# A change to a kernel

A Trainium2 kernel in raw Bass. Each change is traced through the code before it is run; then its result is given, and at the end why.

## The inputs

The reference program's inputs, by name, type and shape:

~~~text
x: float32 [4096, 256]
adj: bool [4096, 4096]
L0_gnn_masked_x: float32 [4096, 256]
L0_gnn_Wlq: float32 [256, 256]
L0_gnn_Wlk: float32 [256, 256]
L0_gnn_Wlv: float32 [256, 256]
L0_gnn_blv: float32 [256]
L0_gnn_Wgq: float32 [256, 256]
L0_gnn_Wgk: float32 [256, 256]
L0_gnn_Wgv: float32 [256, 256]
L0_gnn_bgv: float32 [256]
L0_gnn_Wes: float32 [256, 1]
L0_gnn_Wev: float32 [256, 256]
L0_gnn_bev: float32 [256]
L0_ffn_ln_g: float32 [256]
L0_ffn_ln_b: float32 [256]
L0_ffn_attn_w: float32 [256, 256]
L0_ffn_attn_b: float32 [256]
L0_ffn_gate_w: float32 [8, 256]
L0_ffn_fc1_w: float32 [8, 1024, 256]
L0_ffn_fc1_b: float32 [8, 1024]
L0_ffn_fc2_w: float32 [8, 256, 1024]
L0_ffn_fc2_b: float32 [8, 256]
L0_ffn_next_w: float32 [256, 256]
L0_ffn_next_b: float32 [256]
~~~

## The kernel

This version passes the check below. Parts that the changes do not touch are left out, as marked.

~~~python
import concourse.bass as bass
from concourse import mybir
from contextlib import ExitStack
fp32 = mybir.dt.float32
fp32r = mybir.dt.float32r
uint8 = mybir.dt.uint8
ALU = mybir.AluOpType
ACT = mybir.ActivationFunctionType
AX = mybir.AxisListType
N, D, E, HID = 4096, 256, 8, 1024
P = 128
KD = D // P
NT = N // P
CH = 512
TG = CH // P
NG = N // CH
# ... lines 17 to 31 left out
def wait(engine, semaphore, value):
    if isinstance(value, int) and value <= 0:
        return
    engine.wait_ge(semaphore, value)
# ... lines 36 to 42 left out
def gnn_moe_kernel(nc, x, mx, mxT, adj, wlqT, wlkT, wgkT, wgqT, wgv, bgv, wes, wlv, blv, wev, bev,
# ... lines 44 to 46 left out
    v_dram = scratch("v_scratch", (NT, P, 2 * D))
# ... lines 48 to 55 left out
    with ctx:
# ... lines 57 to 74 left out
        def sem(name):
            return ctx.enter_context(nc.semaphore(name))
        settled = {}
        def settle(engine):
            if engine.engine not in settled:
                settled[engine.engine] = sem(f"settled_{len(settled)}")
            engine.sem_inc(settled[engine.engine], 1)
# ... lines 82 to 90 left out
        lnT_lo = sb("lnT_lo", [P, KD, N], fp32r)
        slots_at = nc.sbuf_base
        SLOT = CH * 4
        rings_at = slots_at + SLOTS * SLOT
        scores = nc.alloc_sbuf_tensor_at("scores", [P, SLOTS, CH], fp32, offset=slots_at)
        rings = region(rings_at, nc.sbuf_usable_end)
        p_hi = rings("p_hi", [P, 3, CH], fp32r)
        p_all = rings("p_all", [P, 2, CH])
        p_lo = rings("p_lo", [P, 2, CH], fp32r)
        uT_at = rings_at + 7 * SLOT
        uT = rings("uT", [P, KD, CH])
        uT_low = nc.alloc_sbuf_tensor_at("uT_low", [P, KD, CH], fp32r, offset=uT_at)
        uT_high = rings("uT_high", [P, KD, CH], fp32r)
        top_keys = rings("top_keys", [P, CH])
        top_spread = rings("top_spread", [P, TG, P])
        early_end = rings_at + 7 * SLOT + 2 * 2 * SLOT + 2 * SLOT
        q_at = early_end
        q_raw = rings("q_raw", [P, 2, KD, CH])
        q_lo = nc.alloc_sbuf_tensor_at("q_lo", [P, 2, KD, CH], fp32r, offset=q_at)
        q_hi = rings("q_hi", [P, 2, KD, CH], fp32r)
        v_in = rings("v_in", [P, VRING, 2, 2 * D], fp32r)
        adj8 = rings("adj8", [P, 2, 4 * CH], uint8)
        bias = rings("bias", [P, 2, CH])
        mxt = rings("mxt", [P, D])
        dotted = rings("dotted", [P, 2, D])
        extras = rings("extras", [P, 2, 2, TG])
        extra_top = rings("extra_top", [P, 2, TG])
        top = rings("top", [P, 2, TG])
        extra_gap = rings("extra_gap", [P, 2, TG])
        extra_exp = rings("extra_exp", [P, 2, 2, TG])
        coefs = rings("coefs", [P, 6, TG])
        den, extra_sum, local_top = coefs[:, 3], coefs[:, 4], coefs[:, 5]
        TAIL = SLOTS - 9
        tail = region(slots_at + TAIL * SLOT, rings_at)
        w_all = nc.alloc_sbuf_tensor_at("w_all", [P, 4, KD, D], fp32, offset=slots_at + TAIL * SLOT)
        w_low = tail("w_low", [P, 4, KD, D], fp32r)
        w_high = tail("w_high", [P, 4, KD, D], fp32r)
        gv_b = tail("gv_b", [P, D])
        attc_b = tail("attc_b", [P, D])
        a = region(slots_at, slots_at + TAIL * SLOT)
        xg = a("xg", [P, 2, TG, D])
        lnf = a("lnf", [P, 2, TG, D])
        mg_raw_at = slots_at + 2 * 2 * TG * D * 4
        mg_lo = a("mg_lo", [P, 2, KD, CH], fp32r)
        mg_raw = nc.alloc_sbuf_tensor_at("mg_raw", [P, 2, KD, CH], fp32, offset=mg_raw_at)
        mg_hi = a("mg_hi", [P, 2, KD, CH], fp32r)
        wq_in = a("wq_in", [P, 2, KD, D])
        wgv_in = a("wgv_in", [P, KD, D])
        qw = a("qw", [P, KD, D])
        qw_hi = a("qw_hi", [P, KD, D], fp32r)
        qw_lo = a("qw_lo", [P, KD, D], fp32r)
        q_out = a("q_out", [P, KD, CH])
        st6 = a("st6", [P, TG, 6])
        mv = a("mv", [P, 2, TG, 2])
        veps = a("veps", [P, TG])
        mhalf = a("mhalf", [P, TG])
        rstd = a("rstd", [P, 2, TG])
        lng = a("lng", [P, KD])
        lnb = a("lnb", [P, KD])
        xsum = a("xsum", [P, KD, NG])
        xtotal = a("xtotal", [P, KD])
        xbar_c = a("xbar_c", [P, KD, P])
        lnb_c = a("lnb_c", [P, KD, P])
        ones = a("ones", [P, P])
        share = a("share", [P, P])
        blv_row = a("blv_row", [1, D])
        wlv0_b = a("wlv0_b", [P, D])
        a2 = region(rings_at, early_end)
        vst = a2("vst", [P, 2, TG, 2 * D], fp32r)
        pa = ExitStack()
        tr_ps = [ps(pa, f"tr_ps{k}") for k in range(KD)]
        q_ps = [ps(pa, f"q_ps{k}") for k in range(KD)]
        qw_ps = ps(pa, "qw_ps")
        gw_ps = ps(pa, "gw_ps")
        row_ps = ps(pa, "row_ps")
        attc_ps = ps(pa, "attc_ps")
        x_in = [sem(f"x_in{i}") for i in range(2)]
        mg_in = [sem(f"mg_in{i}") for i in range(2)]
        wq_loaded, wg_loaded, w_loaded, rows_loaded, wlv_loaded = (
            sem(n) for n in ("wq_loaded", "wg_loaded", "w_loaded", "rows_loaded", "wlv_loaded"))
# ... lines 171 to 178 stand in the diff
            sem(n) for n in ("qw_done", "qw_ready", "qwhi_ready", "qwlo_ready", "gw_done", "gw_ready"))
        xtotal_ready, xbar_ready, xbar_added, xbar_fixed, lnb_ready, rows_done, attc_done, attg_ready = (
            sem(n) for n in ("xtotal_ready", "xbar_ready", "xbar_added", "xbar_fixed", "lnb_ready", "rows_done",
# ... lines 182 to 187 stand in the diff
        mx_loaded, qhi_ready, qlo_ready = sem("mx_loaded"), sem("qhi_ready"), sem("qlo_ready")
        def load_queries(sp, n):
            sp.dma_start(q_raw[:, n % 2], q_dram[n]).then_inc(q_loaded[n % 2], 16)
        def load_adjacency(sp, g):
            sp.dma_start(adj8[:, g % 2], adj[g // (KT // 4), g % (KT // 4)]).then_inc(adj_in[g % 2], 16)
        def load_values(sp, i):
            sp.dma_start(v_in[:, i % VRING].bitcast(fp32),
                         v_dram[2 * i % KT:2 * i % KT + 2].rearrange("t p c -> p t c")).then_inc(v_loaded[i % VRING], 16)
        def load_masked_rows(sp, n, j):
            row = j // 2 * (N // 2) + n * RUN + j % 2 * P
            sp.dma_start(mxt[:, :], mx[row:row + P]).then_inc(mx_loaded, 16)
        def groups(eng, group):
            for g in range(2):
                group(g, g % 2)
            with eng.Fori(1, NG // 2 - 1) as h:
                for pp in range(2):
                    group(2 * h + pp, pp, h=h)
            for g in range(NG - 2, NG):
                group(g, g % 2)
        def is_group(g, *which):
            return isinstance(g, int) and g in which
        with nc.Block() as block:
            @block.sync
            def _(sp):
                def load_x(g, pp):
                    sp.dma_start(xg[:, pp], x[bass.ds(g * CH, CH)].rearrange("(t p) d -> p t d", p=P)).then_inc(x_in[pp], 16)
                def load_masked(g, pp):
                    for m in range(2):
                        sp.dma_start(mg_raw[:, pp, :, m * RUN:(m + 1) * RUN],
                                     mxT[:, bass.ds(m * (N // 2) + g * RUN, RUN)].rearrange("(k p) q -> p k q", p=P)).then_inc(mg_in[pp], 16)
                load_x(0, 0)
                for n, w in enumerate((wlqT, wlkT)):
                    sp.dma_start(wq_in[:, n], kblocks(w)).then_inc(wq_loaded, 16)
                load_masked(0, 0)
                load_x(1, 1)
                load_masked(1, 1)
                sp.dma_start(lng[:, :], ln_g).then_inc(rows_loaded, 16)
                sp.dma_start(lnb[:, :], ln_b).then_inc(rows_loaded, 16)
                for n, w in enumerate((wlv, wev, attn_wT, next_wT)):
                    sp.dma_start(w_all[:, n], kblocks(w)).then_inc(w_loaded, 16)
                sp.dma_start(wlv0_b[:, :], wlv[0].partition_broadcast(P)).then_inc(wlv_loaded, 16)
                sp.dma_start(blv_row[:, :], blv[None, :]).then_inc(wlv_loaded, 16)
                def group(g, pp, h=None):
                    if not is_group(g, NG - 2, NG - 1):
                        sp.wait_ge(ln_ready, g + 1)
                        settle(sp)
                        load_x(g + 2, pp)
                    if is_group(g, 0):
                        sp.wait_ge(qw_done, 1)
                        for n, w in enumerate((wgkT, wgqT)):
                            sp.dma_start(wq_in[:, n], kblocks(w)).then_inc(wg_loaded, 16)
                    if not is_group(g, NG - 2, NG - 1):
                        sp.wait_ge(q_done, 2 * g + 2)
                        settle(sp)
                        load_masked(g + 2, pp)
                    if is_group(g, NG - 2):
                        sp.dma_start(wgv_in[:, :, :], kblocks(wgv)).then_inc(wg_loaded, 16)
                        for dst, row in ((gv_b, bgv), (attc_b, attn_b), (wes_b, wes)):
                            sp.dma_start(dst[:, :], row.partition_broadcast(P)).then_inc(rows_loaded, 16)
                        load_adjacency(sp, 0)
                        load_adjacency(sp, 1)
                        sp.wait_ge(q_stored, 32 * (NG - 2))
# ... lines 250 to 258 stand in the diff
                        sp.dma_start(q_dram[bass.ds(g, 1), :, k, :].rearrange("t p q -> p (t q)"), q_out[:, k, :]).then_inc(q_stored, 16)
                groups(sp, group)
            @block.gpsimd
            def _(pool):
                nc.gpsimd.memset(mhalf[:, :], -0.5).then_inc(consts_ready, 1)
                nc.gpsimd.memset(ones[:, :], 1.0).then_inc(consts_ready, 1)
                nc.gpsimd.memset(share[:, :], 1.0 / N).then_inc(consts_ready, 1)
                nc.gpsimd.memset(ident[:, :], 0.0).then_inc(ident_ready, 1)
                pool.wait_ge(ident_ready, 1)
                nc.gpsimd.affine_select(out=ident[:, :], in_=ident[:, :], compare_op=ALU.not_equal, fill=1.0, base=0,
                                        pattern=[[-1, P]], channel_multiplier=1).then_inc(ident_ready, 1)
                pool.wait_ge(consts_ready, 3)
                def reciprocal_deviation(g, pp):
                    pool.wait_ge(mv_ready, 4 * g + 4)
                    settle(pool)
                    nc.gpsimd.tensor_scalar(veps[:, :], mv[:, pp, :, 1], EPS, 0.0, ALU.add, ALU.add).then_inc(veps_ready, 1)
                    pool.wait_ge(veps_ready, g + 1)
                    nc.gpsimd.tensor_tensor(out=rstd[:, pp, :], in0=veps[:, :], in1=mhalf[:, :], op=ALU.pow).then_inc(rstd_ready, 1)
                def low_masked(g, pp):
                    pool.wait_ge(mhi_ready, g + 1)
                    nc.gpsimd.tensor_tensor(out=mg_lo[:, pp, 0], in0=mg_raw[:, pp, 0], in1=mg_hi[:, pp, 0].bitcast(fp32),
                                            op=ALU.subtract).then_inc(mlo_0_ready, 1)
                def group(g, pp, h=None):
                    if not is_group(g, NG - 1):
                        reciprocal_deviation(g + 1, 1 - pp)
                        low_masked(g + 1, 1 - pp)
                    pool.wait_ge(vhi_ready, g + 1)
                    nc.gpsimd.tensor_tensor(out=vst[:, pp, :, D:2 * D], in0=lnf[:, pp],
                                            in1=vst[:, pp, :, 0:D].bitcast(fp32), op=ALU.subtract).then_inc(vlo_ready, 1)
                reciprocal_deviation(0, 0)
                low_masked(0, 0)
                groups(pool, group)
            @block.vector
            def _(dve):
                def moments(g, pp, h):
                    dve.wait_ge(x_in[pp], 16 * h + 16)
                    for j in range(TG):
                        nc.vector.bn_stats(st6[:, j], xg[:, pp, j]).then_inc(stats_done, 1)
                    dve.wait_ge(stats_done, 4 * g + 4)
                    settle(dve)
                    for j in range(TG):
                        nc.vector.bn_aggr(mv[:, pp, j], st6[:, j]).then_inc(mv_ready, 1)
                def low_masked(g, pp):
                    dve.wait_ge(mhi_ready, g + 1)
                    nc.vector.tensor_tensor(mg_lo[:, pp, 1], mg_raw[:, pp, 1], mg_hi[:, pp, 1].bitcast(fp32),
                                            ALU.subtract).then_inc(mlo_ready, 1)
                def group(g, pp, h=None):
                    h = g // 2 if h is None else h
                    dve.wait_ge(rstd_ready, g + 1)
                    for j in range(TG):
                        last = nc.vector.tensor_scalar(lnf[:, pp, j, 1:D], xg[:, pp, j, 1:D], mv[:, pp, j, 0:1], rstd[:, pp, j:j + 1],
                                                       ALU.subtract, ALU.mult)
                    last.then_inc(ln_ready, 1)
                    if not is_group(g, NG - 1):
                        moments(g + 1, 1 - pp, h + pp)
                    if is_group(g, 0):
                        dve.wait_ge(qwhi_ready, 1)
                        nc.vector.tensor_tensor(qw_lo[:, :, :], qw[:, :, :], qw_hi[:, :, :].bitcast(fp32),
                                                ALU.subtract).then_inc(qwlo_ready, 1)
                        low_masked(0, 0)
                    for k in range(KD):
                        dve.wait_ge(thi_ready, 2 * g + k + 1)
                        nc.vector.tensor_tensor(lnT_lo[:, k, bass.ds(g * CH, CH)], tr_ps[k][:, :],
                                                lnT_hi[:, k, bass.ds(g * CH, CH)].bitcast(fp32), ALU.subtract).then_inc(tlo_ready, 1)
                    if not is_group(g, NG - 1):
                        low_masked(g + 1, 1 - pp)
                nc.vector.memset(lnf[:, :, :, 0:1], 1.0).then_inc(ones_ready, 1)
                moments(0, 0, 0)
                dve.wait_ge(qw_done, 1)
                for m in range(KD):
                    nc.vector.tensor_scalar(qw[:, m], qw_ps[:, m * D:(m + 1) * D], qw_ps[:, m * D:m * D + 1], None,
                                            ALU.subtract).then_inc(qw_ready, 1)
                dve.wait_ge(ones_ready, 1)
                groups(dve, group)
                dve.wait_ge(w_loaded, 64)
                dve.wait_ge(wlv_loaded, 32)
                for k in range(KD):
                    nc.vector.tensor_tensor(w_all[:, WLV, k], w_all[:, WLV, k], wlv0_b[:, :], ALU.subtract).then_inc(wlv_ready, 1)
                dve.wait_ge(wlv_ready, 2)
                nc.vector.tensor_copy(w_all[0:1, WLV, 0, :], blv_row[:, :]).then_inc(wlv_ready, 1)
                dve.wait_ge(thi_ready, 2 * NG)
                nc.vector.tensor_reduce(xtotal[:, :], xsum[:, :, :], AX.X, ALU.add).then_inc(xtotal_ready, 1)
                dve.wait_ge(xtotal_ready, 1)
                dve.wait_ge(consts_ready, 3)
                for k in range(KD):
                    nc.vector.tensor_scalar(xbar_c[:, k], share[:, :], xtotal[:, k:k + 1], None, ALU.mult).then_inc(xbar_ready, 1)
                dve.wait_ge(rows_loaded, 16 * 5)
                dve.wait_ge(attc_done, 1)
                nc.vector.tensor_tensor(attc_b[:, :], attc_ps[:, 0:D], attc_b[:, :], ALU.add).then_inc(row_ready, 1)
                dve.wait_ge(xbar_added, 1)
                nc.vector.tensor_scalar(xbar_c[0:1, 0], gw_ps[0:1, 0:P], -1.0, 1.0, ALU.mult, ALU.add).then_inc(xbar_fixed, 1)
                dve.wait_ge(rows_done, 1)
                nc.vector.tensor_tensor(gv_b[:, :], row_ps[:, 0:D], gv_b[:, :], ALU.add).then_inc(row_ready, 1)
                nc.vector.tensor_copy(wg_b[:, :], row_ps[:, D:2 * D]).then_inc(row_ready, 1)
            @block.scalar
            def _(act):
                def high_masked(g, pp, h):
# ... lines 356 to 365 stand in the diff
                    for k in range(KD):
                        act.wait_ge(tr_done, 2 * g + k + 1)
                        nc.scalar.activation(lnT_hi[:, k, bass.ds(g * CH, CH)], tr_ps[k][:, :], ACT.Copy,
                                             accum_out=xsum[:, k, bass.ds(g, 1)]).then_inc(thi_ready, 1)
                    if not is_group(g, NG - 1):
                        high_masked(g + 1, 1 - pp, h + pp)
                    if is_group(g, 0):
                        act.wait_ge(rows_loaded, 16 * 2)
                        act.wait_ge(consts_ready, 3)
                        for k in range(KD):
                            nc.scalar.activation(lnb_c[:, k], ones[:, :], ACT.Copy, scale=lnb[:, k:k + 1]).then_inc(lnb_ready, 1)
                    if is_group(g, NG - 1):
                        act.wait_ge(q_loaded[0], 16)
                        nc.scalar.activation(q_hi[:, 0], q_raw[:, 0], ACT.Copy).then_inc(qhi_ready, 1)
                    wait(act, q_stored, 32 * g)
                    for k in range(KD):
                        act.wait_ge(q_done, 2 * g + k + 1)
                        nc.scalar.activation(q_out[:, k, :], q_ps[k][:, :], ACT.Copy).then_inc(q_copied, 1)
                    if is_group(g, 1):
                        act.wait_ge(w_loaded, 64)
                        act.wait_ge(attc_done, 1)
                        for k in range(KD):
                            nc.scalar.activation(w_all[:, WATT, k], w_all[:, WATT, k], ACT.Copy,
                                                 scale=lng[:, k:k + 1]).then_inc(attg_ready, 1)
                    if is_group(g, NG - 2):
                        act.wait_ge(gw_done, 1)
                        nc.scalar.activation(wq_in[:, 0], gw_ps[:, :].rearrange("p (k n) -> p k n", k=KD), ACT.Copy).then_inc(gw_ready, 1)
# ... lines 393 to 398 stand in the diff
                    for m in range(KD):
                        for k in range(KD):
                            last = nc.tensor.matmul(out[:, m * D:(m + 1) * D], wq_in[:, 0, k, m * P:(m + 1) * P], wq_in[:, 1, k, :],
                                                    start=k == 0, stop=k == KD - 1)
                    last.then_inc(done, 1)
                def group(g, pp, h=None):
                    def queries(m):
                        pe.wait_ge(mlo_ready, g + 1)
                        pe.wait_ge(mlo_0_ready, g + 1)
                        if m == 0:
                            wait(pe, q_copied, 2 * g)
                        ms = slice(m * P, (m + 1) * P)
                        split_product(nc, q_ps[m][:, :],
                                      [(qw_hi[:, k, ms], qw_lo[:, k, ms]) for k in range(KD)],
                                      [(mg_hi[:, pp, k], mg_lo[:, pp, k]) for k in range(KD)]).then_inc(q_done, 1)
                    if is_group(g, NG - 1):
                        queries(0)
                    pe.wait_ge(ln_ready, g + 1)
                    wait(pe, tlo_ready, 2 * g)
                    for k in range(KD):
                        for j in range(TG):
                            last = nc.tensor.transpose(tr_ps[k][:, j * P:(j + 1) * P], lnf[:, pp, j, k * P:(k + 1) * P], ident[:, :])
                        last.then_inc(tr_done, 1)
                    if is_group(g, 0):
                        pe.wait_ge(qwlo_ready, 1)
                    if not is_group(g, NG - 1):
                        queries(0)
                    queries(1)
                    if is_group(g, 1):
                        pe.wait_ge(lnb_ready, 2)
                        pe.wait_ge(w_loaded, 64)
                        for k in range(KD):
                            last = nc.tensor.matmul(attc_ps[:, 0:D], lnb_c[:, k], w_all[:, WATT, k], start=k == 0, stop=k == KD - 1)
                        last.then_inc(attc_done, 1)
                    if is_group(g, NG - 2):
                        pe.wait_ge(wg_loaded, 32)
                        fold(gw_ps, gw_done)
                pe.wait_ge(wq_loaded, 32)
                fold(qw_ps, qw_done)
                pe.wait_ge(ident_ready, 2)
                groups(pe, group)
                pe.wait_ge(xbar_ready, 2)
                pe.wait_ge(gw_ready, 1)
                for k in range(KD):
                    last = nc.tensor.matmul(gw_ps[:, 0:P], ones[:, :], xbar_c[:, k], start=k == 0, stop=k == KD - 1)
                last.then_inc(xbar_added, 1)
                pe.wait_ge(wg_loaded, 48)
                pe.wait_ge(xbar_fixed, 1)
                for n, w in enumerate((wgv_in, wq_in[:, 0])):
                    for k in range(KD):
                        last = nc.tensor.matmul(row_ps[:, n * D:(n + 1) * D], xbar_c[:, k], w[:, k, :],
                                                start=k == 0, stop=k == KD - 1)
                last.then_inc(rows_done, 1)
        pa.close()
        pb = ExitStack()
        s_ps = [ps(pb, f"s_ps{i}") for i in range(3)]
        u_ps = [ps(pb, f"u_ps{k}") for k in range(KD)]
        kept_ps = ps(pb, "kept_ps")
        mb_ps = ps(pb, "mb_ps")
        mt_ps = ps(pb, "mt_ps")
        score_done, bias_ready, masked, kept, centred = (
            sem(n) for n in ("score_done", "bias_ready", "masked", "kept", "centred"))
        phi_ready, pall_ready, plo_ready, pv_done = (sem(n) for n in ("phi_ready", "pall_ready", "plo_ready", "pv_done"))
        turned, local_ready, top_ready, spread_ready, spread_done = (
            sem(n) for n in ("turned", "local_ready", "top_ready", "spread_ready", "spread_done"))
        extra_dotted, extra_topped, gap_ready, extra_exped = (
            sem(n) for n in ("extra_dotted", "extra_topped", "gap_ready", "extra_exped"))
        u0_copied, u1_copied, uhigh_ready, ulow_ready, u_stored = (
            sem(n) for n in ("u0_copied", "u1_copied", "uhigh_ready", "ulow_ready", "u_stored"))
        sum_done, gsum_ready, den_ready, rden_ready, coef_ready, coef_stored = (
            sem(n) for n in ("sum_done", "gsum_ready", "den_ready", "rden_ready", "coef_ready", "coef_stored"))
        STEPS = TILES + LAG
        def ends_block(t):
            x = t - LAG
            return x // KT - 1 if x >= KT and x % KT == 0 else None
# ... lines 474 to 480 stand in the diff
                for r, row in enumerate((gv_b, attc_b)):
                    sp.dma_start(rows_dram[r], row[:, :]).then_inc(rows_stored, 16)
                sp.wait_ge(wlo_ready, 4)
                sp.dma_start(whi_dram, w_high[:, :, :, :].bitcast(fp32)).then_inc(w_stored, 16)
                sp.dma_start(wlo_dram, w_low[:, :, :, :].bitcast(fp32)).then_inc(w_stored, 16)
                for t in range(STEPS + 8):
                    n, k = divmod(t, KT)
                    if t % 4 == 0 and 2 <= t // 4 + 1 < TILES // 4:
                        sp.wait_ge(bias_ready, t)
                        load_adjacency(sp, t // 4 + 1)
                    i = (t - LAG + 4) // 2
                    if (t - LAG) % 2 == 0 and VRING <= i < TILES // 2:
                        sp.wait_ge(pv_done, 2 * i - 4)
                        load_values(sp, i)
                    if k == 1 and 1 <= n < BLOCKS - 1:
                        sp.wait_ge(score_done, KT * n)
                        load_queries(sp, n + 1)
                    if k in (7, 13, 19, 25) and n < BLOCKS:
                        m = 4 * n + (k - 7) // 6 + 1
                        if m < 4 * BLOCKS:
                            sp.wait_ge(extra_dotted, 2 * m)
                            load_masked_rows(sp, m // 4, m % 4)
                    ended = ends_block(t - 3)
                    if ended is not None:
                        sp.wait_ge(ulow_ready, 2 * ended + 2)
                        sp.dma_start(uhi_dram[ended], uT_high[:, :, :].bitcast(fp32)).then_inc(u_stored, 16)
                        sp.dma_start(ulo_dram[ended], uT_low[:, :, :].bitcast(fp32)).then_inc(u_stored, 16)
                    ended = ends_block(t - 6)
                    if ended is not None:
                        sp.wait_ge(coef_ready, 3 * ended + 3)
                        sp.dma_start(coef_dram[ended], coefs[:, 0:3]).then_inc(coef_stored, 16)
                sp.wait_ge(w_stored, 32)
                sp.wait_ge(rows_stored, 32)
                sp.wait_ge(u_stored, 32 * BLOCKS)
                sp.wait_ge(coef_stored, 16 * BLOCKS)
            @block.gpsimd
            def _(pool):
                def bias_of(t):
                    if t % 4 == 0:
                        g = t // 4
                        pool.wait_ge(adj_in[g % 2], 16 * (g // 2) + 16)
                    wait(pool, masked, t - 1)
                    nc.gpsimd.tensor_scalar(bias[:, t % 2], adj8[:, t // 4 % 2, t % 4 * CH:(t % 4 + 1) * CH], -MASKED, MASKED,
                                            ALU.mult, ALU.add).then_inc(bias_ready, 1)
                def low_weight(y):
                    pool.wait_ge(phi_ready, y + 1)
                    pool.wait_ge(pall_ready, y + 1)
                    wait(pool, pv_done, y - 1)
                    nc.gpsimd.tensor_tensor(out=p_lo[:, y % 2], in0=p_all[:, y % 2], in1=p_hi[:, y % 3].bitcast(fp32),
                                            op=ALU.subtract).then_inc(plo_ready, 1)
                def low_queries(n, k):
                    pool.wait_ge(qhi_ready, n + 1)
                    nc.gpsimd.tensor_tensor(out=q_lo[:, n % 2, k], in0=q_raw[:, n % 2, k], in1=q_hi[:, n % 2, k].bitcast(fp32),
                                            op=ALU.subtract).then_inc(qlo_ready, 1)
                def low_result(n, k):
                    pool.wait_ge(uhigh_ready, n + 1)
                    pool.wait_ge(sum_done, n + 1)
                    nc.gpsimd.tensor_tensor(out=uT_low[:, k], in0=uT[:, k], in1=uT_high[:, k].bitcast(fp32),
                                            op=ALU.subtract).then_inc(ulow_ready, 1)
                low_queries(0, 0)
                low_queries(0, 1)
                bias_of(0)
                for n in range(4):
                    pool.wait_ge(whi_ready, n + 1)
                    nc.gpsimd.tensor_tensor(out=w_low[:, n], in0=w_all[:, n], in1=w_high[:, n].bitcast(fp32),
                                            op=ALU.subtract).then_inc(wlo_ready, 1)
                    bias_of(n + 1) if n == 0 else None
                for t in range(STEPS):
                    n, k = divmod(t, KT)
                    if t > 0 and t + 1 < TILES:
                        bias_of(t + 1)
                    y = t - LAG + AHEAD
                    if 0 <= y < TILES:
                        low_weight(y)
                    if k in (10, 11) and n + 1 < BLOCKS:
                        low_queries(n + 1, k - 10)
                    for d in range(KD):
                        ended = ends_block(t - 1 - d)
                        if ended is not None:
                            low_result(ended, d)
# ... lines 561 to 819 left out
        u_loaded, mt_loaded, x_loaded, b_loaded, w_back, rows_back = (
            sem(n) for n in ("u_loaded", "mt_loaded", "x_loaded", "b_loaded", "w_back", "rows_back"))
        raw_in = [sem(f"raw_in{i}") for i in range(4)]
        out_stored = [sem(f"out_stored{i}") for i in range(2)]
        (ehi_ready, elo_ready, mthi_ready, mtlo_ready, ktpart_ready, kt_ready,
         proj_done, comb_ready, vp_taken, resm_ready, x1_ready) = (sem(n) for n in (
             "ehi_ready", "elo_ready", "mthi_ready", "mtlo_ready", "ktpart_ready", "kt_ready",
             "proj_done", "comb_ready", "vp_taken", "resm_ready", "x1_ready"))
        (half2_ready, cst_done, cmv_ready, cve_ready, crstd_ready, xf_ready, xn_ready, xfa_ready, nt_done, nthi_ready, ntlo_ready,
         att_done, xa_ready, xt_done, xthi_ready, xtlo_ready) = (sem(n) for n in (
             "half2_ready", "cst_done", "cmv_ready", "cve_ready", "crstd_ready", "xf_ready", "xn_ready", "xfa_ready", "nt_done",
             "nthi_ready", "ntlo_ready", "att_done", "xa_ready", "xt_done", "xthi_ready", "xtlo_ready"))
        (fc1_done, gelu_done, hhi_ready, hlo_ready, fc2_done, y_ready, yhi_ready, ylo_ready, z_done, zt_ready, zg_ready, o_ready,
         x1_saved, x1_moved) = (sem(n) for n in (
# ... lines 834 to 845 left out
        y_half_done = sem("y_half_done")
        def last_layer_bank(e, m):
            return h_ps[0] if is_tile(e, E - 1) and m == 1 else zp_ps
        with nc.Block() as block:
            @block.sync
            def _(sp):
                def load_weights(e, i):
                    wait(sp, elo_ready, 8 * e - 6 + 2 * i)
                    settle(sp)
# ... lines 855 to 859 left out
                def load_inputs(n):
                    for m in range(2):
                        row = m * (N // 2) + n * RUN
                        sp.dma_start(mT[:, :, m * RUN:(m + 1) * RUN], mxT[:, bass.ds(row, RUN)].rearrange("(k p) q -> p k q", p=P)).then_inc(mt_loaded, 16)
                    for m in range(2):
                        row = m * (N // 2) + n * RUN
                        tiles = slice(2 * m, 2 * m + 2)
                        sp.dma_start(mx4[:, tiles], mx[bass.ds(row, RUN)].rearrange("(t p) d -> p t d", p=P)).then_inc(x_loaded, 16)
                        sp.dma_start(x4[:, tiles], x[bass.ds(row, RUN)].rearrange("(t p) d -> p t d", p=P)).then_inc(x_loaded, 16)
                def load_tokens(n):
                    wait(sp, x1_ready, 2 * n)
                    settle(sp)
                    load_results(n)
                    load_inputs(n)
                def store(e):
                    for m in range(2):
                        sp.wait_ge(o_ready, 2 * e + m + 1)
                        settle(sp)
                        sp.dma_start(out[bass.ds(m * (N // 2) + e * RUN, RUN)].rearrange("(t p) d -> p t d", p=P),
                                     o4[:, m]).then_inc(out_stored[m], 16)
                def save(n):
                    sp.wait_ge(x1_ready, 2 * n + 2)
                    settle(sp)
                    wait(sp, x1_moved, 16 * n)
                    settle(sp)
                    sp.dma_start(x1_mid[:, :, :], x1_next[:, :, :]).then_inc(x1_saved, 16)
                def body(e, here=True, ahead=True, past=True, beyond=True):
# ... lines 887 to 890 left out
                    if here:
                        sp.wait_ge(x1_saved, 16 * e + 16)
                        settle(sp)
                        wait(sp, o_ready, 2 * e)
                        settle(sp)
# ... lines 896 to 917 left out
            def _(pool):
                def reciprocal_deviation(n, r):
                    pool.wait_ge(cmv_ready, 8 * n + 2 * r + 2)
                    settle(pool)
# ... lines 922 to 931 left out
                def extra_values(n):
                    pool.wait_ge(u_loaded, 48 * n + 48)
                    settle(pool)
                    wait(pool, vp_taken, 4 * n)
                    for tt in range(TG):
                        wait(pool, kt_ready, 4 * n + tt)
                        settle(pool)
# ... lines 939 to 986 left out
            def _(dve):
# ... lines 988 to 1004 left out
                def moments(n, r, tiles):
# ... lines 1006 to 1008 left out
                    settle(dve)
# ... lines 1010 to 1097 left out
            def _(act):
# ... lines 1099 to 1121 left out
                def part(e, j, here=True, ahead=True, past=True, beyond=True):
                    n = e + 1
                    if here:
                        act.wait_ge(fc1_done, 8 * e + j + 1)
                        wait(act, fc2_done, 8 * e + j + 1 - HR)
                        nc.scalar.activation(hf[:, j % HR], h_ps[j % 2][:, :], ACT.Gelu,
                                             bias=b1_c[:, bass.ds(8 * e + j, 1)]).then_inc(gelu_done, 1)
# ... lines 1129 to 1143 left out
                def finish(e, here=True, ahead=True, past=True, beyond=True):
# ... lines 1145 to 1148 left out
                    if here:
                        for k in range(KD):
# ... lines 1151 to 1154 left out
                            nc.scalar.activation(yf[:, k], y_ps[k][:, :], ACT.Identity, bias=b2_c[:, bass.ds(2 * e + k, 1)]).then_inc(y_ready, 1)
# ... lines 1156 to 1316 left out
~~~

## The check

Each version is built for the chip and then run in the instruction-level simulator with its race detector on. The run must end, and the outputs must be finite and agree with the reference within bounds. A version can fail by a data race, a semaphore race, a deadlock, NaN or inf, wrong values, a read of memory that it has not written, or a refusal by the build. The simulator fills memory that was never written with NaN and refuses most reads of bytes that still belong to an earlier tile.

## Change 1, to the kernel above

~~~diff
--- before.py
+++ after.py
@@ -171,8 +171,8 @@
         ident_ready, consts_ready, ones_ready = sem("ident_ready"), sem("consts_ready"), sem("ones_ready")
         stats_done, mv_ready, veps_ready, rstd_ready, ln_ready = (
             sem(n) for n in ("stats_done", "mv_ready", "veps_ready", "rstd_ready", "ln_ready"))
-        vhi_ready, vlo_ready, v_stored, tr_done, thi_ready, tlo_ready = (
-            sem(n) for n in ("vhi_ready", "vlo_ready", "v_stored", "tr_done", "thi_ready", "tlo_ready"))
+        vhi_ready, vlo_ready, tr_done, thi_ready, tlo_ready = (
+            sem(n) for n in ("vhi_ready", "vlo_ready", "tr_done", "thi_ready", "tlo_ready"))
         mhi_ready, mlo_ready, mlo_0_ready, q_done, q_copied, q_stored = (
             sem(n) for n in ("mhi_ready", "mlo_ready", "mlo_0_ready", "q_done", "q_copied", "q_stored"))
         qw_done, qw_ready, qwhi_ready, qwlo_ready, gw_done, gw_ready = (
@@ -182,6 +182,7 @@
                              "attc_done", "attg_ready"))
         wlv_ready, whi_ready, wlo_ready, w_stored, row_ready, rows_stored = (
             sem(n) for n in ("wlv_ready", "whi_ready", "wlo_ready", "w_stored", "row_ready", "rows_stored"))
+        v_stored = [sem(f"v_stored{i}") for i in range(2)]
         q_loaded = [sem(f"q_loaded{i}") for i in range(2)]
         adj_in = [sem(f"adj_in{i}") for i in range(2)]
         v_loaded = [sem(f"v_loaded{i}") for i in range(VRING)]
@@ -250,9 +251,6 @@
                         load_queries(sp, 0)
                         load_queries(sp, 1)
                         load_masked_rows(sp, 0, 0)
-                    sp.wait_ge(vlo_ready, g + 1)
-                    settle(sp)
-                    sp.dma_start(v_dram[bass.ds(g * TG, TG)].rearrange("t p c -> p t c"), vst[:, pp].bitcast(fp32)).then_inc(v_stored, 16)
                     sp.wait_ge(q_copied, 2 * g + 2)
                     settle(sp)
                     for k in range(KD):
@@ -356,10 +354,16 @@
                     act.wait_ge(mg_in[pp], 32 * h + 32)
                     wait(act, q_done, 2 * g - 2)
                     nc.scalar.activation(mg_hi[:, pp], mg_raw[:, pp], ACT.Copy).then_inc(mhi_ready, 1)
+                def store_values(g, pp):
+                    act.wait_ge(vlo_ready, g + 1)
+                    settle(act)
+                    act.dma_start(v_dram[bass.ds(g * TG, TG)].rearrange("t p c -> p t c"), vst[:, pp].bitcast(fp32)).then_inc(v_stored[pp], 16)
                 def group(g, pp, h=None):
                     h = g // 2 if h is None else h
+                    if not is_group(g, 0):
+                        store_values(g - 1, 1 - pp)
                     act.wait_ge(ln_ready, g + 1)
-                    wait(act, v_stored, 16 * (g - 1))
+                    wait(act, v_stored[pp], 16 * h)
                     nc.scalar.activation(vst[:, pp, :, 0:D], lnf[:, pp], ACT.Copy).then_inc(vhi_ready, 1)
                     if is_group(g, 0):
                         high_masked(0, 0, 0)
@@ -393,6 +397,7 @@
                 act.wait_ge(qw_ready, 2)
                 nc.scalar.activation(qw_hi[:, :, :], qw[:, :, :], ACT.Copy).then_inc(qwhi_ready, 1)
                 groups(act, group)
+                store_values(NG - 1, (NG - 1) % 2)
             @block.tensor
             def _(pe):
                 def fold(out, done):
@@ -474,7 +479,8 @@
         with nc.Block() as block:
             @block.sync
             def _(sp):
-                sp.wait_ge(v_stored, 16 * NG)
+                for pp in range(2):
+                    sp.wait_ge(v_stored[pp], 16 * (NG // 2))
                 for i in range(VRING):
                     load_values(sp, i)
                 sp.wait_ge(row_ready, 3)
~~~

### Trace

1. Hunks in order.
 - The single semaphore `v_stored` leaves the name list.
 - `v_stored = [sem(f"v_stored{i}") for i in range(2)]` makes one semaphore per half of `vst`.
 - Sync's `group` loses `sp.wait_ge(vlo_ready, g + 1)`, its settle and the store of `vst[:, pp]` to `v_dram`.
 - ACT gains `store_values`, called as `store_values(g - 1, 1 - pp)` at the head of each group except 0. Its wait before writing `vst` becomes `wait(act, v_stored[pp], 16 * h)`.
 - After `groups(act, group)`, ACT issues `store_values(NG - 1, (NG - 1) % 2)`.
 - The second block's sync waits 16 * (NG // 2) on each semaphore.

2. Trips and stores. N / CH = 8, so NG = 8. Static groups are 0 and 1, the loop runs h = 1, 2 for groups 2 to 5, and static groups 6 and 7 end it. Group 1 stores 0 from half 0. Group 2 (h = 1, pp = 0) stores 1 from half 1, and group 3 stores 2 from half 0. Group 7 stores 6 from half 0. The trailing call stores 7 from half 1. Inside the loop `is_group(g, 0)` is false because g is not an int, so no store is skipped. Each of 0 to 7 is stored once, from the half that its writer used. Rows `bass.ds(g * TG, TG)` run from 0:4 to 28:32 and NT is 32, so all stay in bounds.

3. Can ACT overwrite `vst[:, pp]` while an earlier store reads it? Group g needs the store of g - 2. Stores of parity pp issued by then number h: group 2 waits for 16 on `v_stored[0]`, group 5 (h = 2) for 32 on `v_stored[1]`, group 7 (h = 3) for 48 on `v_stored[1]`. Groups 0 and 1 give 0, and `wait` returns at once. The other half's store, just issued, counts on another semaphore. Pool's write of columns D:2D follows `vhi_ready` g + 1, which comes after ACT's wait. The half is free before either writer touches it.

4. Can two increments meet one of these waits? The next store on `v_stored[pp]` is issued one group after ACT has waited for all earlier ones on that semaphore, so at most one store per semaphore is in flight. The Trainium skill's page "DMA: Bandwidth & Descriptors" asks for one semaphore per in-flight slot, because a later DMA's early engine completions can fill an earlier count; the split does that. The final waits want 64 = 4 stores × 16 on each, and each semaphore has exactly four stores. The counts agree.

5. Does a store read finished data? `store_values(g, ...)` waits for `vlo_ready` g + 1. Pool posts it on its subtraction, which followed `pool.wait_ge(vhi_ready, g + 1)`, posted on ACT's own write. Both column halves have therefore completed before the DMA is issued, and ACT's program order is not what carries this. The source is SBUF, the target DRAM, and the bitcast makes it `fp32`. The DMA page allows plain copies from the ACT queue as hardware-generated DMAs. The operands are legal.

6. Does ACT's new wait close a cycle? At group g it needs pool's subtraction for g - 1. Pool's group g - 1 first runs `reciprocal_deviation(g, ...)`, needing `mv_ready` 4g + 4, then `low_masked(g, ...)`, needing `mhi_ready` g + 1.
 - For g = 1: DVE issues `moments(1)` in its group 0 right after `ln_ready`, needing `x_in[1]` from sync's opening loads. ACT's group 0 ends its masked work with `high_masked(1, ...)`, whose wait 2g - 2 is 0. Both precede ACT group 1.
 - For g = 4: `moments(4)` sits in DVE group 3 and needs x 4, loaded in sync group 2 after `ln_ready` 3; sync got there after `q_copied` 4, from ACT group 1. `high_masked(4)` sits in ACT group 3 and needs `q_done` 6 and mg 4, loaded after `q_done` 6, all from PE groups up to 2.
 - For g = 7: `moments(7)` in DVE group 6 and `high_masked(7)` in ACT group 6 follow the same pattern. The trailing store needs `vlo_ready` 8; pool's group 7 skips the lookahead and needs only `vhi_ready` 8.
 Every dependency lies in ACT group g - 1 or earlier, so no cycle forms.

7. Did sync's removed wait protect its later loads? `load_x(g + 2)` keeps `ln_ready`, after DVE's statistics and normalisation reads of that half. `load_masked(g + 2)` keeps `q_done` 2g + 2, and PE's queries waited for both low halves, hence for the raw readers. The store of `q_out` keeps `q_copied`. `load_queries` keeps `q_stored` 32 * 6 and writes `q_raw`, which starts at `early_end`, beyond `a2`. None leaned on `vlo_ready`.

8. Does DVE's rewrite of `lnf[:, pp]` lose an order on pool's read of it for g - 2? DVE waits for `rstd_ready` g + 1, posted by pool after that subtraction on its queue. There is now a further chain: ACT group g - 1 waits for `vlo_ready` g - 1 before its `thi_ready` increments, and DVE's group g - 1 waits for those. The order is explicit, and stronger than before.

9. Does later use of the `vst` bytes race with the last store? `vst` holds 2 * 4 * 512 * 4 = 16384 bytes, eight slots from `rings_at`, under `p_hi`, `p_all`, `p_lo` and the first slot of `uT`. The writers of `p_hi` and `p_all` are in left-out lines. Sync still waits for both stores' full counts before it issues the value loads, the third adjacency group (t = 4) and masked rows 1 to 3. The completion point sits exactly where the old `16 * NG` wait sat, so whatever chain those writers hang on through sync still includes it. `v_dram` reads by `load_values` follow both waits.

10. Names and resources. `settle(act)` creates a semaphore for ACT if none exists, with a name from the dictionary's length. Growth is one or two semaphores against the 256 on the core, of which some are reserved, and the printed lists come to roughly 150. No tile grows. ACT already addresses `lnT_hi` by loop expressions, and the g - 1 offset is at least 1 in the loop. The printed lines show no remaining use of `v_stored` as a single semaphore.

11. Weighing. No fault was found. The riskiest new access is the ACT-issued read of `vst` beside the next write of the same half; `wait(act, v_stored[pp], 16 * h)` closes it, and `vlo_ready` closes the producer side. The forecast is a pass, with residual doubt only on unseen phase-two writers.

Verdict before the run: it passes the check (chance of passing: 88 in 100).

### Result

The version passed the check. It also gave the right result on a Trainium2 chip.

## Why change 1 passed

A near version failed with a semaphore race:

~~~text
SemaphoreRace: Activation (I-648) waits for semaphore $119 v_stored >= 16, which can be met by Activation (I-605) (incremented it to 16) and also by Activation (I-641) (incremented it to 32): on hardware the wait may pass after either.
~~~

From that version to this one:

~~~diff
--- before.py
+++ after.py
@@ -172,6 +172,6 @@
         stats_done, mv_ready, veps_ready, rstd_ready, ln_ready = (
             sem(n) for n in ("stats_done", "mv_ready", "veps_ready", "rstd_ready", "ln_ready"))
-        vhi_ready, vlo_ready, v_stored, tr_done, thi_ready, tlo_ready = (
-            sem(n) for n in ("vhi_ready", "vlo_ready", "v_stored", "tr_done", "thi_ready", "tlo_ready"))
+        vhi_ready, vlo_ready, tr_done, thi_ready, tlo_ready = (
+            sem(n) for n in ("vhi_ready", "vlo_ready", "tr_done", "thi_ready", "tlo_ready"))
         mhi_ready, mlo_ready, mlo_0_ready, q_done, q_copied, q_stored = (
             sem(n) for n in ("mhi_ready", "mlo_ready", "mlo_0_ready", "q_done", "q_copied", "q_stored"))
@@ -183,4 +183,5 @@
         wlv_ready, whi_ready, wlo_ready, w_stored, row_ready, rows_stored = (
             sem(n) for n in ("wlv_ready", "whi_ready", "wlo_ready", "w_stored", "row_ready", "rows_stored"))
+        v_stored = [sem(f"v_stored{i}") for i in range(2)]
         q_loaded = [sem(f"q_loaded{i}") for i in range(2)]
         adj_in = [sem(f"adj_in{i}") for i in range(2)]
@@ -357,5 +358,5 @@
                     act.wait_ge(vlo_ready, g + 1)
                     settle(act)
-                    act.dma_start(v_dram[bass.ds(g * TG, TG)].rearrange("t p c -> p t c"), vst[:, pp].bitcast(fp32)).then_inc(v_stored, 16)
+                    act.dma_start(v_dram[bass.ds(g * TG, TG)].rearrange("t p c -> p t c"), vst[:, pp].bitcast(fp32)).then_inc(v_stored[pp], 16)
                 def group(g, pp, h=None):
                     h = g // 2 if h is None else h
@@ -363,5 +364,5 @@
                         store_values(g - 1, 1 - pp)
                     act.wait_ge(ln_ready, g + 1)
-                    wait(act, v_stored, 16 * (g - 1))
+                    wait(act, v_stored[pp], 16 * h)
                     nc.scalar.activation(vst[:, pp, :, 0:D], lnf[:, pp], ACT.Copy).then_inc(vhi_ready, 1)
                     if is_group(g, 0):
@@ -479,5 +480,6 @@
             @block.sync
             def _(sp):
-                sp.wait_ge(v_stored, 16 * NG)
+                for pp in range(2):
+                    sp.wait_ge(v_stored[pp], 16 * (NG // 2))
                 for i in range(VRING):
                     load_values(sp, i)
~~~

The easiest place to break is ACT's reuse of a `vst` half. At the head of group g, ACT issues the store of g - 1 from the other half. It then overwrites its own half, which needs only the store of g - 2 to be complete. `wait(act, v_stored[pp], 16 * h)` counts only that half's stores, and `.then_inc(v_stored[pp], 16)` is the only increment. ACT has waited out each earlier store of a half before it issues the next one.

The near version waits with `wait(act, v_stored, 16 * (g - 1))` on one semaphore. In group 2 that is 16, while stores 0 and 1 may both be in flight. These are likely I-605 and I-641, the increments to 16 and 32 in the message. The rule comes from the message and from the Trainium skill's DMA page: in-flight DMAs sharing a semaphore can fill each other's count, so in-flight slots whose increments nothing orders need a semaphore each where a wait counts only some of them.

The same wait stood in the passing kernel. There, sync issued each q store after the v store of the same group, and ACT's `wait(act, q_stored, 32 * g)` in the preceding group already covered the read of `vst` by store g - 2. Within one ring a later packet's write comes after an earlier packet's read, so this likely protected the half where both stores were spread over the same DMA engines. Moving the v stores to ACT's queue removed that cover.

The trace in hindsight. The forecast was right. Step 4 decided it: one store in flight per semaphore, and four stores × 16 = 64 on each, matching `16 * (NG // 2)`. Step 3's counts hold too: 16 at group 2, 32 at group 5, 48 at group 7. Step 9 rested on left-out lines, among them the writers of `p_hi` and `p_all`; the run found no race there. Step 10's total is an estimate, because `VRING` is not printed; the build accepted the semaphores.

To carry over. When a DMA moves to another engine's queue, recheck each wait on its semaphore for a second store in flight that can fill the count, and for cover that came from later DMAs on the old queue. Where nothing orders the increments and a wait counts only some of them, give each in-flight buffer half its own semaphore and recount the waits per half.
